# A change to a kernel

A Trainium2 kernel in raw Bass. Each change is traced through the code before it is run; then its result is given, and at the end why.

## The inputs

From the reference program:

~~~python
kernel_name = 'mk_conv_seq_d1_conv_nhwc192_r4_ff4c45'
~~~

The reference program's inputs, by name, type and shape:

~~~text
x: float32 [16, 56, 56, 48]
L0_conv_norm1_g: float32 [48]
L0_conv_norm1_b: float32 [48]
L0_conv_qkv_w: float32 [48, 144]
L0_conv_qkv_b: float32 [144]
L0_conv_rpb_table: float32 [169, 6]
L0_conv_proj_w: float32 [48, 48]
L0_conv_proj_b: float32 [48]
L0_conv_norm2_g: float32 [48]
L0_conv_norm2_b: float32 [48]
L0_conv_fc1_w: float32 [48, 192]
L0_conv_fc1_b: float32 [192]
L0_conv_fc2_w: float32 [192, 48]
L0_conv_fc2_b: float32 [48]
~~~

## The kernel

This version passes the check below. Parts that the changes do not touch are left out, as marked.

~~~python
import numpy as np
import concourse.bass as bass
from concourse import mybir
from contextlib import ExitStack
B, H, W, C = 16, 56, 56, 48
WS, SS, NH = 7, 3, 6
N = WS * WS
HD = C // NH
HID = 4 * C
NWX = W // WS
EPS = 1e-5
UW = 16
UNITS = B * (H // WS) * NWX // UW
EDGE = UNITS - UNITS // (H // WS)
TOK = UW * N
CH = 7
PT = TOK // CH
HALF = TOK // 2
PAIRS = UW // 2
G, HP = 2, 3
GP = 64
AP_ = GP + N
FULL = 128
KQ = 32
KD = HP * HD
MROW = KQ + KD
HEADS = HP * G
LOW = HD * HEADS
ROWS = LOW + HD * HEADS
TROW = ROWS
HL = 2 * C + 1
COLS = HP * N
CP = HD + 1
# ... lines 34 to 42 left out
WV = 2 * FULL
WF1 = WV + C
WF1B = WF1 + FULL
WP = WF1B + 2 * FULL
WCOLS = WP + C
HTOK = 4 * PT
GW = HTOK + FULL - PT
WPS = WCOLS
YW = C + 1
EARLY = 7
LATE = UNITS - 5
DEEP = 4
# ... lines 55 to 60 stand in the diff
          (slice(KROWS + 19, KROWS + 20), 0, slice(LOW, LOW + 1)))
def exists(u):
    return not isinstance(u, int) or 0 <= u < UNITS
def done(u):
    return min(max(u + 1, 0), UNITS) if isinstance(u, int) else u + 1
def wait(engine, semaphore, value):
    if not (isinstance(value, int) and value <= 0):
        engine.wait_ge(semaphore, value)
# ... lines 69 to 72 left out
def swin_block_kernel(nc, x, weights, gains, shifts, w2, b2, rpb, headrow_d, grow_d, maskt, ident, onescol, out):
    f32, f16, bf16 = mybir.dt.float32, mybir.dt.float16, mybir.dt.bfloat16
    ALU, ACT, AX = mybir.AluOpType, mybir.ActivationFunctionType, mybir.AxisListType
    ctx = ExitStack()
    with ctx:
        def sb(name, shape, dt, within=ctx):
            return within.enter_context(nc.sbuf_tensor(name, shape, dt))
        def sem(name):
            return ctx.enter_context(nc.semaphore(name))
        xres_all = sb("xres", [AP_, UNITS, CH * C], f32)
        xres = xres_all[0:PT, :, :]
        nmean = sb("nmean", [PT, UNITS, CH], f32)
        nmean2 = sb("nmean2", [PT, UNITS, CH], f32)
        sqsum2 = sb("sqsum2", [PT, UNITS, CH], f32)
        rstd2 = sb("rstd2", [PT, UNITS, CH], f32)
        early, middle, last = slice(0, EARLY), slice(EARLY, LATE), slice(LATE, UNITS)
        xc = [sb(f"xc{i}", [PT, CH, C], f32) for i in range(2)]
        sq = sb("sq", [PT, CH, C], f32)
        ssum = sb("ssum", [PT, CH], f32)
        sqsum = sb("sqsum", [PT, CH], f32)
        var = sb("var", [PT, CH], f32)
        rstd = sb("rstd", [PT, CH], f32)
# ... lines 95 to 103 stand in the diff
        wh = sb("wh", [HL, WCOLS + 1], f16)
        wl = sb("wl", [HL, WCOLS + 1], f16)
        w2h = sb("w2h", [128, 3, C], f16)
        w2l = sb("w2l", [128, 3, C], f16)
        b2t = sb("b2t", [PT, C], f32)
        b2r = sb("b2r", [1, 2, CH, C], f16)
        ones = sb("ones", [1, FULL], f16)
        idt = sb("idt", [FULL, FULL], f16)
# ... lines 112 to 114 left out
        psT = aux.bitcast(f16)
        psM = banks[2].bitcast(f16)[:, 6 * FULL:6 * FULL + AP_]
        s_x = [sem(f"x_loaded{i}") for i in range(2)]
        s_const = sem("weights_loaded")
        s_tabs = sem("tables_loaded")
        s_prep = sem("weights_prepared")
# ... lines 121 to 139 left out
        s_klow = sem("k_low_ready")
# ... lines 141 to 148 left out
        s_sb = sem("score_operands_ready")
        s_tb = [sem(f"tscore_operands_ready{i}") for i in range(2)]
        s_qg = sem("q_blocks_ready")
        s_kg = [sem(f"k_blocks_of_group{g}_ready") for g in range(G)]
        s_kz = sem("k_groups_cleared")
# ... lines 154 to 161 stand in the diff
        s_s = sem("scores_full")
        s_max = sem("rowmax_ready")
        s_m16 = sem("m16_ready")
        s_mtp = sem("m_transposed")
        s_mT = sem("mT_ready")
# ... lines 167 to 190 left out
        s_hT = [sem(f"mlp_x_transposed{i}") for i in range(DEEP)]
# ... lines 192 to 197 left out
        NCONST, NTABS, NZERO = 16 * 5, 16 * 6, 16 * 6
# ... lines 199 to 211 left out
        def mlp_centre(pool, u, par):
            wait(pool, s_mxn, done(u - 2))
            nc.gpsimd.tensor_tensor(xc[par][:, :, :], x_of(u), spread(of_unit(nmean2, u)), ALU.add).then_inc(s_mxc, 1)
        def mlp_scale(pool, u, par):
            pool.wait_ge(s_mxc, done(u))
            wait(pool, s_mlo, done(u - 2))
# ... lines 218 to 232 left out
        def spread(column):
            return column.unsqueeze(2).to_broadcast([PT, CH, C])
        def ln_sum(dve, u, n):
            wait(dve, s_mean, n - 1)
# ... lines 237 to 240 left out
        def ln_centre(pool, u, par, n):
            wait(pool, s_xn, n - 2)
# ... lines 243 to 245 left out
        def ln_square(act, par, n):
            wait(act, s_sqsum, n - 1)
            act.wait_ge(s_xc, n)
            nc.scalar.activation(sq[:, :, :], xc[par][:, :, :], ACT.Square).then_inc(s_sq, 1)
        def ln_sum_squares(dve, n):
            dve.wait_ge(s_sq, n)
            wait(dve, s_var, n - 1)
# ... lines 253 to 257 left out
        def ln_rsqrt(pool, n):
            wait(pool, s_xn, n - 1)
            pool.wait_ge(s_var, n)
            nc.gpsimd.tensor_tensor(rstd[:, :], var[:, :], mhalf[:, :], ALU.pow).then_inc(s_pow, 1)
        def ln_scale(pool, par, n):
            wait(pool, s_xlo, n - 1)
            pool.wait_ge(s_pow, n + 1)
            nc.gpsimd.tensor_tensor(xn[:, :, :], xc[par][:, :, :], rstd[:, :].unsqueeze(2).to_broadcast([PT, CH, C]),
                                    ALU.mult).then_inc(s_xn, 1)
        def ln_high(act, n):
            act.wait_ge(s_xn, n)
            wait(act, s_xtp, n - 1)
# ... lines 270 to 274 left out
        def x_transposes(pe, n):
            pe.wait_ge(s_xlo, n)
            for c in range(CH):
                i = nc.tensor.transpose(psT[:, c * PT:(c + 1) * PT], xtok[:, c, :], idt[0:PT, 0:PT])
            i.then_inc(s_xtp, 1)
        actx = ExitStack()
        ctx.enter_context(actx)
        def sba(name, shape, dt):
# ... lines 283 to 292 stand in the diff
        bs_h = sba("bs_h", [AP_, 4, COLS], f16)
        bt_h = sba("bt_h", [AP_, 4, COLS], f16)
        bt_l = sba("bt_l", [AP_, 4, COLS], f16)
# ... lines 296 to 302 stand in the diff
        QAB = [sba(f"QAB{i}", [FULL, 2, UW, N], f16) for i in range(2)]
        KA = [sba(f"KA{i}", [FULL, UW, N], f16) for i in range(2)]
        KM = sba("KM", [FULL, UW, N], f16)
        QAg = [sba(f"QAg{i}", [FULL, UW, G, GP], f16) for i in range(2)]
        KAh = [sba(f"KAh{i}", [FULL, HP, UW, N], f16) for i in range(2)]
        KAg = [sba(f"KAg{i}", [FULL, UW, G, GP], f16) for i in range(2)]
        Qh = [sba(f"Qh{i}", [FULL, 2, HP, UW, N], f16) for i in range(2)]
        Vn = [sba(f"Vn{i}", [FULL, 2, G, PAIRS * HP, CP], f16) for i in range(2)]
        Vb = [sba(f"Vb{i}", [FULL, 2, 2, G, PAIRS * HP * CP], f16) for i in range(2)]
        rowmax = sba("rowmax", [AP_, UW, HP], f32)
        m16 = sba("m16", [AP_, FULL], f16)
        mT = sba("mT", [HP * UW, AP_], f16)
        p32 = [sba(f"p32_{i}", [AP_, HP, 2, GP], f32) for i in range(4)]
        pl = [sba(f"pl{i}", [AP_, HP, 2, GP], f16) for i in range(4)]
        rsum = sba("rsum", [AP_, 2, 4 * HP, G], f32)
        on = sba("on", [AP_, PAIRS, C], f32)
        otok = sba("otok", [AP_, PAIRS, FULL], f16)
        OT = sba("OT", [HL, TOK + FULL - PT], f16)
        xc2 = sba("xc2", [PT, CH, C], f32)
        sq2 = sba("sq2", [PT, CH, C], f32)
        def p_high(p):
            return p32[p % 4][:, :, :, :].bitcast(bf16)[:, :, :, 1::2]
        def attention_phase(e, step, weights, tables):
            step(-3, 1, False)
            step(-2, 0, False)
            if weights:
                weights()
            if tables:
                tables()
            for t in range(-1, 5):
                step(t, t % 2, False)
            with e.Fori(5, EDGE - 2, 2) as i:
                step(i, 1, False)
                step(i + 1, 0, False)
            for t in range(EDGE - 1, EDGE + 2):
                step(t, t % 2, False)
            with e.Fori(EDGE + 2, UNITS - 5, 2) as i:
                step(i, 0, True)
                step(i + 1, 1, True)
            for t in range(UNITS - 4, UNITS + 5):
                step(t, t % 2, True)
        def wrapped(u, late):
            return u >= EDGE if isinstance(u, int) else late
        block = actx.enter_context(nc.Block())
        @block.sync
        def _(sp):
            def load(u, par):
                wait(sp, s_x[par], 8 * (u - par))
                sp.dma_start(xres[:, bass.ds(u, 1), :], x[bass.ds(u, 1), :, :].rearrange("u p n -> p u n")).then_inc(s_x[par], 16)
            load(0, 0)
            sp.dma_start(w32[0:2 * C], weights[0:2 * C]).then_inc(s_const, 16)
            sp.dma_start(w32[2 * C:HL], weights[2 * C:HL]).then_inc(s_const, 16)
            load(1, 1)
            for dst, src in ((rpb32[0:PT], rpb[0:PT]), (rpb32[PT:AP_], rpb[PT:AP_]), (mask32[0:PT], maskt[0:PT]),
                             (mask32[PT:AP_], maskt[PT:AP_]), (w2f[:], w2), (b2t[:], b2)):
                sp.dma_start(dst, src).then_inc(s_tabs, 16)
            def clear_blocks():
                sp.wait_ge(s_vz, 1)
                zeros = KAh[1][:, :, :, :].rearrange("p a w n -> p (a w n)")
                for k in Qh:
                    for level in range(2):
                        sp.dma_start(k[:, level, :, :, :].rearrange("p a w n -> p (a w n)"), zeros).then_inc(s_zero, 16)
                for k in Vb:
                    flat = k[:, :, :, :, :].rearrange("p l w g n -> p (l w g n)")
                    sp.dma_start(flat, zeros[:, 0:8 * PAIRS * HP * CP]).then_inc(s_zero, 16)
# ... lines 368 to 387 stand in the diff
                             KAg[par][0:LOW, :, :, :].rearrange("p w g n -> p (w g n)")).then_inc(s_kb[par], 16)
            def step(t, par, late):
                new = 1 - par
                if isinstance(t, int) and t == 0:
                    sp.wait_ge(s_zero, NZERO)
                    sp.wait_ge(s_expanded, 1)
# ... lines 394 to 400 stand in the diff
                        sp.dma_start(Qh[new][TROW + g:TROW + g + 1, 1, :, :, :].rearrange("o a w n -> o (a w) n"),
                                     mT[:, g * GP:g * GP + N]).then_inc(s_mrow, 16)
                if exists(t + 1):
                    sp.wait_ge(s_klow, 2 * done(t + 1))
                    for hp in range(HP):
                        sp.dma_start(KAh[new][hp:ROWS:HP, hp, :, :], KA[new][hp:ROWS:HP, :, :]).then_inc(s_sb, 16)
                if exists(t):
                    if not exists(t + 1):
                        sp.wait_ge(s_qlow, 2 * done(t))
# ... lines 410 to 421 stand in the diff
                    for w in range(2):
                        for g in range(G):
# ... lines 424 to 440 stand in the diff
                    load(t + 5, new)
                if isinstance(t, int) and t == EDGE + 1:
                    load(t + 6, par)
                if isinstance(t, int) and UNITS + 2 <= t < UNITS + 2 + FRONT:
                    u = t - UNITS - 2
# ... lines 446 to 452 stand in the diff
            pool.wait_ge(s_pow, 1)
            for k in KAh:
                i = nc.gpsimd.memset(k[:, :, :, :], 0.0)
            i.then_inc(s_vz, 1)
            def step(t, par, late):
# ... lines 458 to 464 left out
                    low(t - 2, 3)
                    low(t - 2, 4)
                if exists(t + 2):
                    ln_rsqrt(pool, t + 3)
                if exists(t - 2):
# ... lines 470 to 475 stand in the diff
                if exists(t - 1):
                    low(t - 1, 0)
                if exists(t + 3):
                    ln_centre(pool, t + 3, 1 - par, t + 4)
                if exists(t - 1):
                    low(t - 1, 1)
                    low(t - 1, 2)
                if exists(t - 4):
                    pool.wait_ge(s_xres, done(t - 4))
                    wait(pool, s_sq2, done(t - 5))
                    nc.gpsimd.tensor_tensor(xc2[:, :, :], x_of(t - 4), spread(of_unit(nmean2, t - 4)), ALU.add).then_inc(s_xc2, 1)
                if isinstance(t, int) and t == UNITS + 1:
# ... lines 488 to 493 left out
                if isinstance(t, int) and t == UNITS + 1:
# ... lines 495 to 497 left out
            def prepare_tables():
                chain = [0]
                def link(i):
                    chain[0] += 1
                    i.then_inc(s_tlink, 1)
                    pool.wait_ge(s_tlink, chain[0])
                pool.wait_ge(s_scaled, 1)
                bias = [rpb32[:, k:k + 1, :].to_broadcast([AP_, 4, COLS]) for k in range(2)]
                nc.gpsimd.tensor_tensor(bs_h[:, :, :], mask32[:, :, :], bias[0], ALU.add)
# ... lines 507 to 513 stand in the diff
                act.dma_start(dst[:], src).then_inc(s_const, 16)
            def step(t, par, late):
                new = 1 - par
                def k_high(j):
                    act.wait_ge(s_kfull, 2 * (t + 1) + j + 1)
                    wait(act, s_klow, 2 * t + j + 1)
                    nc.scalar.activation(KM[:, 8 * j:8 * j + 8, :], lin[:, 0:HALF].rearrange("p (w n) -> p w n", n=N),
                                         ACT.Copy, scale=lorow[:, 0:1]).then_inc(s_khigh, 1)
                def q_high(j):
                    src = (aux, lin)[j][:, 0:HALF].rearrange("p (w n) -> p w n", n=N)
                    act.wait_ge(s_qfull, 2 * (t + 1) + j + 1)
                    if j == 0:
                        wait(act, s_qg, done(t - 1))
                        if exists(t - 1):
                            act.wait_ge(s_tb[new], blocks_of(t - 1, new))
                    nc.scalar.activation(QAB[new][:, 0, 8 * j:8 * j + 8, :], src, ACT.Copy,
# ... lines 530 to 537 left out
                def exp(u, p):
                    act.wait_ge(s_st, PAIRS * u + p + 1)
                    wait(act, s_pv, PAIRS * u + p - 3)
                    src = st[p % 2][0:AP_, 0:2 * COLS].rearrange("p (w a n) -> p w a n", w=2, n=N)
                    nc.scalar.activation(p32[p % 4][:, :, :, 0:N].rearrange("p a w n -> p w a n"), src, ACT.Exp,
                                         scale=1.0 / SB).then_inc(s_exp, 1)
                if exists(t - 2):
                    exp(t - 2, 4)
# ... lines 546 to 551 stand in the diff
                    act.wait_ge(s_otp, done(t - 3))
                    nc.scalar.activation(OT[:, 0:TOK].rearrange("p (w n) -> p w n", n=N),
                                         psT[0:HL, :].rearrange("p (w n) -> p w n", n=GP)[:, :, 0:N],
                                         ACT.Copy).then_inc(s_OT, 1)
                if exists(t - 5):
                    act.wait_ge(s_xc2, done(t - 5))
                    wait(act, s_sqsum2, done(t - 6))
# ... lines 559 to 565 left out
                if isinstance(t, int) and t == UNITS + 1:
                    act.wait_ge(s_var2, 1)
                    deviation(slice(0, LATE)).then_inc(s_std2, 1)
                if exists(t):
                    wait(act, s_st, PAIRS * done(t - 2))
                    act.wait_ge(s_klow, 2 * done(t))
                    nc.scalar.activation(KAg[par][0:KROWS, :, 0, 0:N], KA[par][0:KROWS, :, :], ACT.Copy,
                                         scale=grow[0:KROWS, 0:1]).then_inc(s_kg[0], 1)
# ... lines 574 to 579 left out
                if exists(t):
                    nc.scalar.activation(KAg[par][0:KROWS, :, 1, 0:N], KA[par][0:KROWS, :, :], ACT.Copy,
                                         scale=grow[0:KROWS, 1:2]).then_inc(s_kg[1], 1)
# ... lines 583 to 598 left out
                    nc.scalar.activation(otok[:, :, 0:C], on[:, :, :], ACT.Copy).then_inc(s_ohi, 1)
                if exists(t + 1):
                    v_high()
                if exists(t + 3):
                    ln_square(act, new, t + 4)
# ... lines 604 to 615 stand in the diff
            nc.tensor.matmul(banks[0][0:HL, 0:WF1], shift[:, 0, :], w32[0:C, 0:WF1], start=True, stop=True).then_inc(s_prep_p, 1)
            nc.tensor.matmul(banks[6][0:HL, 0:WP - WF1], shift[:, 1, :], w32[0:C, WF1:WP], start=True, stop=True)\
              .then_inc(s_prep_p, 1)
            def step(t, par, late):
                new = 1 - par
# ... lines 621 to 624 left out
                def k_piece(j):
                    if j == 0:
                        pe.wait_ge(s_xT, done(t + 1))
                        wait(pe, s_xres, done(t - 4))
                        if not exists(t - 4):
                            wait(pe, s_qlow, 2 * done(t))
# ... lines 631 to 633 left out
                def q_piece(j):
                    if j == 0:
                        wait(pe, s_OT, done(t - 3))
                        if not exists(t - 3):
                            wait(pe, s_vlow, done(t))
# ... lines 639 to 641 left out
                def v_piece():
# ... lines 643 to 646 left out
                    for p in range(PAIRS):
                        tok = xT[new][:, 2 * p:2 * p + 2, :].rearrange("p w n -> p (w n)")
                        dst = aux[:, 0:PAIRS * C].rearrange("p (g a n) -> p g a n", g=G, n=HP * HD)[:, :, p, :]
                        nc.tensor.matmul(dst, tok, wh[:, WV:WV + C].rearrange("p (g n) -> p g n", g=G), start=True, stop=False)
                        i = nc.tensor.matmul(dst, tok, wl[:, WV:WV + C].rearrange("p (g n) -> p g n", g=G), start=False, stop=True)
                    i.then_inc(s_vfull, 1)
                def out_piece():
                    pe.wait_ge(s_OT, done(t - 3))
                    wait(pe, s_qlow, 2 * done(t + 1))
                    if not exists(t + 1):
                        wait(pe, s_xres, done(t - 4))
                    for c in range(CH):
                        tok = OT[:, c * PT:c * PT + FULL]
                        dst = lin[:, c * YW:(c + 1) * YW]
                        nc.tensor.matmul(dst, tok, wh[:, WP:WP + YW], start=True, stop=False)
                        i = nc.tensor.matmul(dst, tok, wl[:, WP:WP + YW], start=False, stop=True)
                    i.then_inc(s_out, 1)
                def bias_pair(bank, table, in_last_strip, p, start):
                    kind = 2 * in_last_strip
                    if p % 4 == 3:
                        src = table[:, kind:kind + 2, :]
                    else:
                        src = table[:, kind:kind + 1, :].to_broadcast([AP_, 2, COLS])
                    nc.tensor.matmul(bank[:, 0:2 * COLS].rearrange("p (w n) -> p w n", w=2), idt[0:AP_, :], src,
                                     start=start, stop=False, skip_group_check=True)
                def scores(u, upar, p):
                    bank = sc[:, p % 2, :]
                    if p == 0 and isinstance(u, int) and u == 0:
                        pe.wait_ge(s_tables, 1)
                    if p == 0:
                        pe.wait_ge(s_sb, 16 * HP * done(u))
                        pe.wait_ge(s_qg, done(u))
                    if p % 2 == 0:
                        wait(pe, s_max, PAIRS // 2 * u + p // 2)
                    bias_pair(bank, bs_h, wrapped(u, late), p, True)
                    for w in range(2):
                        i = nc.tensor.matmul(bank[:, w * COLS:(w + 1) * COLS],
                                             QAg[upar][:, 2 * p + w, :, :].rearrange("p g n -> p (g n)"),
                                             KAh[upar][:, :, 2 * p + w, :], start=False, stop=True, skip_group_check=True)
                    i.then_inc(s_s, 1)
                def t_scores(u, upar, p):
                    bank = st[p % 2]
                    if p == 0:
                        pe.wait_ge(s_tb[upar], blocks_of(u, upar))
                        for g in range(G):
# ... lines 692 to 699 stand in the diff
                        for level in range(2):
                            i = nc.tensor.matmul(bank[:, w * COLS:(w + 1) * COLS],
                                                 (KAg, KB)[level][upar][:, 2 * p + w, :, :].rearrange("p g n -> p (g n)"),
                                                 Qh[upar][:, level, :, 2 * p + w, :], start=False, stop=True, skip_group_check=True)
                    i.then_inc(s_st, 1)
                def pv(u, upar, p):
                    pe.wait_ge(s_pl, PAIRS * u + p + 1)
                    if p == 0:
                        pe.wait_ge(s_vb[upar], v_blocks_of(u, upar))
                    if p % 4 == 0:
                        wait(pe, s_norm, 2 * (u - 1) + p // 4 + 1)
                    for hp in range(HP):
                        at = (p % 4 * HP + hp) * 2 * G * CP
                        dst = po[p // 4][:, at:at + 2 * G * CP].rearrange("p (w g d) -> p w g d", w=2, g=G)
                        for k, (pr, level) in enumerate(((p_high(p), 0), (p_high(p), 1), (pl[p % 4], 0))):
                            v = Vb[upar][0:AP_, level, :, :, (p * HP + hp) * CP:(p * HP + hp + 1) * CP]
                            i = nc.tensor.matmul(dst, pr[:, hp, :, :].rearrange("p w n -> p (w n)"), v,
                                                 start=(k == 0), stop=(k == 2))
                    i.then_inc(s_pv, 1)
                if isinstance(t, int) and t == 2:
                    pe.wait_ge(s_prep, 2)
                if exists(t - 1):
                    pe.wait_ge(s_m16, done(t - 1))
# ... lines 723 to 728 stand in the diff
                        pe.wait_ge(s_vlow, done(t))
                    else:
                        wait(pe, s_OT, done(t - 4))
# ... lines 732 to 740 stand in the diff
                if exists(t):
                    scores(t, par, 2)
                    scores(t, par, 3)
                if exists(t + 1):
                    k_piece(1)
# ... lines 746 to 748 left out
                if exists(t):
                    scores(t, par, 4)
                    scores(t, par, 5)
# ... lines 752 to 758 left out
                if exists(t):
                    scores(t, par, 6)
                if exists(t + 1):
                    q_piece(1)
                if exists(t):
                    scores(t, par, 7)
# ... lines 765 to 781 left out
                if exists(t - 1):
                    t_scores(t - 1, new, 4)
                    t_scores(t - 1, new, 5)
                    pv(t - 1, new, 1)
                if exists(t + 1):
# ... lines 787 to 792 stand in the diff
        @block.vector
        def _(dve):
            chain = [0]
            def link(i):
                chain[0] += 1
                i.then_inc(s_link, 1)
                dve.wait_ge(s_link, chain[0])
            for k in (*QAg, *KAg):
                i = nc.vector.memset(k[:, :, :, :], 0.0)
            i.then_inc(s_kz, 1)
# ... lines 803 to 807 left out
            def clear_values():
                for k in Vn:
                    link(nc.vector.memset(k[:, :, :, :, HD:CP], 0.0))
                    for w in range(2):
                        nc.vector.memset(k[w * GP:w * GP + N, 0, :, :, HD:CP], SV / SO)
            def clear_outputs():
# ... lines 814 to 817 left out
                for k in pl:
                    nc.vector.memset(k[:, :, :, N:GP], 1.0)
                nc.vector.memset(m16[:, :], 0.0)
                nc.vector.memset(rowmax[:, :, :], 0.0)
                for k in p32:
                    nc.vector.memset(k[:, :, :, N:GP], 1.0)
            def expand_low(strip, part):
                rows = low_rows[strip].rearrange("p a (i w) n -> p a i w n", i=2)
                if part < HP:
                    return nc.vector.tensor_copy(rows[:, part, :, 0:NWX - 1, :],
                                                 bt_l[:, 2 * strip, part * N:(part + 1) * N].unsqueeze(1).unsqueeze(1)
                                                 .to_broadcast([AP_, 2, NWX - 1, N]))
                return nc.vector.tensor_copy(rows[:, :, :, NWX - 1, :],
                                             bt_l[:, 2 * strip + 1, :].rearrange("p (a n) -> p a n", n=N).unsqueeze(2)
                                             .to_broadcast([AP_, HP, 2, N]))
            flat = "p w n -> p (w n)"
            def step(t, par, late):
                new = 1 - par
                def k_low(j):
                    piece = slice(8 * j, 8 * j + 8)
                    dve.wait_ge(s_khigh, 2 * (t + 1) + j + 1)
                    if j == 0:
                        for g in range(G):
                            wait(dve, s_kg[g], done(t - 1))
                        wait(dve, s_sb, 16 * HP * done(t - 1))
# ... lines 843 to 845 left out
                def q_low(j):
                    piece = slice(8 * j, 8 * j + 8)
                    dve.wait_ge(s_qhigh, 2 * (t + 1) + j + 1)
                    nc.vector.scalar_tensor_tensor(QAB[new][0:LOW, 1, piece, :],
                                                   (aux, lin)[j][0:LOW, 0:HALF].rearrange("p (w n) -> p w n", n=N),
                                                   SQ / (SX * SWT), QAB[new][0:LOW, 0, piece, :],
# ... lines 852 to 859 left out
                def block(dst, src, g):
                    return nc.vector.tensor_scalar(dst[:, :, g, 0:N], src, grow[:, g:g + 1], None, ALU.mult)
                def rmax(p):
                    dve.wait_ge(s_s, PAIRS * t + p + 2)
                    if p == 0:
                        wait(dve, s_m16, done(t - 1))
                    nc.vector.tensor_reduce(rowmax[:, 2 * p:2 * p + 4, :].rearrange("p (k w) a -> p k (w a)", k=2),
                                            sc[0:AP_, :, 0:2 * COLS].rearrange("p k (a n) -> p k a n", n=N),
                                            AX.X, ALU.max).then_inc(s_max, 1)
                def invert_sums(b):
                    dve.wait_ge(s_pv, PAIRS * (t - 2) + 4 * b + 4)
                    sums = po[b][0:AP_, 0:4 * HP * 2 * G * CP].rearrange("p (a w g d) -> p a w g d", w=2, g=G, d=CP)[:, :, 0, :, HD]
                    nc.vector.reciprocal(rsum[:, b, :, :], sums).then_inc(s_rsum, 1)
                def normalize(b):
                    dve.wait_ge(s_rsum, 2 * (t - 2) + b + 1)
                    for w in range(2):
                        r = slice(w * GP, w * GP + N)
                        o = po[b][r, 0:4 * HP * 2 * G * CP].rearrange("p (a w g d) -> p a w g d", w=2, g=G, d=CP)[:, :, w, :, :]
                        dst = on[r, 4 * b:4 * b + 4, :].rearrange("p a (h g d) -> p (a h) g d", g=G, d=HD)
                        rs = rsum[r, b, :, :]
                        i = nc.vector.tensor_tensor(dst, o[:, :, :, 0:HD], rs.unsqueeze(3).to_broadcast([N, 4 * HP, G, HD]),
                                                    ALU.mult)
                    i.then_inc(s_norm, 1)
                if isinstance(t, int) and t == UNITS + 1:
                    dve.wait_ge(s_sqsum2, LATE)
                    half_variance(slice(0, LATE)).then_inc(s_var2, 1)
                if exists(t - 1):
                    dve.wait_ge(s_mtp, done(t - 1))
                    wait(dve, s_mrow, 16 * G * done(t - 2))
                    nc.vector.tensor_copy(mT[:, :], psM[0:HP * UW, :]).then_inc(s_mT, 1)
                if exists(t + 2):
                    ln_sum_squares(dve, t + 3)
                if isinstance(t, int) and t == -2:
                    clear_outputs()
                    scale_weights()
                if exists(t):
# ... lines 896 to 906 stand in the diff
                    k_low(1)
                if exists(t - 2):
                    invert_sums(0)
                if exists(t):
                    rmax(4)
# ... lines 912 to 914 left out
                if exists(t - 2):
                    wait(dve, s_olo, done(t - 3))
                    normalize(0)
                if isinstance(t, int) and t == UNITS:
# ... lines 919 to 922 left out
                    b2 = b2t[0:1, :].unsqueeze(1).to_broadcast([1, CH, C])
# ... lines 924 to 927 left out
                if isinstance(t, int) and t == -1:
# ... lines 929 to 934 left out
                if exists(t):
                    rmax(6)
# ... lines 937 to 941 left out
                if exists(t + 1):
                    wait(dve, s_s, PAIRS * done(t - 1))
# ... lines 944 to 947 left out
                if exists(t):
                    dve.wait_ge(s_max, PAIRS // 2 * done(t))
                    nc.vector.tensor_scalar(m16[:, 0:HP * UW].rearrange("p (a w) -> p a w", a=HP),
                                            rowmax[:, :, :].rearrange("p w a -> p a w"), -1.0 / SM, LOGP * SB / SM,
                                            ALU.mult, ALU.add).then_inc(s_m16, 1)
                if exists(t - 3):
                    dve.wait_ge(s_out, done(t - 3))
                    y = lin[0:PT, 0:CH * YW].rearrange("p (c n) -> p c n", n=YW)
# ... lines 956 to 959 left out
                if isinstance(t, int) and t == UNITS + 1:
                    dve.wait_ge(s_std2, 1)
                    link(invert_deviation(early))
                    link(square_times_variance(nc.vector, early, link))
                    refined(early).then_inc(s_rstd2, 1)
                if isinstance(t, int) and UNITS + 2 <= t < UNITS + 2 + FRONT:
                    mlp_low(dve, t - UNITS - 2, t - UNITS - 2)
                if isinstance(t, int) and t == -1:
# ... lines 968 to 970 left out
                if isinstance(t, int) and t == 0:
                    prepare_late_weights()
                if isinstance(t, int) and 0 < t <= HP:
                    expand_low(1, t - 1)
                if isinstance(t, int) and t == HP + 1:
                    expand_low(1, HP).then_inc(s_expanded, 1)
            row = w32[2 * C:HL, :]
            def scale_weights():
                link(nc.vector.memset(wqkv[:, 0:WV], 0.0))
                nc.vector.memset(wqkv[2 * C:HL, WK + TROW:WK + TROW + G], SM / SQ)
                dve.wait_ge(s_const, NCONST)
                link(nc.vector.tensor_reduce(lorow[:, :], idt[:, LOW:ROWS], AX.X, ALU.add))
                nc.vector.tensor_scalar(lorow[:, :], lorow[:, :], SQ / (SX * SWT), None, ALU.mult)
                for g in range(G):
                    nc.vector.tensor_reduce(grow[:, g:g + 1], idt[:, g:FULL:G], AX.X, ALU.add)
                dve.wait_ge(s_prep_p, 2)
                link(nc.vector.tensor_tensor(row[:, 0:WF1], row[:, 0:WF1], banks[0][2 * C:HL, 0:WF1], ALU.add))
                link(nc.vector.tensor_scalar(w32[0:2 * C, 0:WF1], w32[0:2 * C, 0:WF1], gain[:, 0:1], None, ALU.mult))
                link(nc.vector.tensor_scalar(w32[:, WQ:WQ + FULL], w32[:, WQ:WQ + FULL], float(HD ** -0.5), None, ALU.mult))
            def prepare_weights():
                for j in range(HEADS):
                    at = j % G * KQ + j % HP * HD
                    for half in range(2):
                        first = half * LOW + j
                        nc.vector.tensor_copy(wqkv[:, WQ:WV].rearrange("p (a n) -> p a n", a=2)
                                              [:, :, first:first + HEADS * (HD - 1) + 1:HEADS],
                                              w32[:, WQ:WV].rearrange("p (a n) -> p a n", a=2)[:, :, at:at + HD])
# ... lines 998 to 1001 left out
                link(nc.vector.tensor_scalar(wh[:, WQ:WF1], wqkv[:, :], SWT, None, ALU.mult))
                nc.vector.scalar_tensor_tensor(wl[:, WQ:WF1], wqkv[:, :], SWT, wh[:, WQ:WF1],
                                               ALU.mult, ALU.subtract).then_inc(s_prep, 1)
            def prepare_late_weights():
                link(nc.vector.tensor_tensor(row[:, WF1:WP], row[:, WF1:WP], banks[6][2 * C:HL, 0:WP - WF1], ALU.add))
                link(nc.vector.tensor_scalar(w32[0:2 * C, WF1:WP], w32[0:2 * C, WF1:WP], gain[:, 1:2], None, ALU.mult))
                link(nc.vector.tensor_scalar(wh[:, WF1:WCOLS], w32[:, WF1:WCOLS], SWT, None, ALU.mult))
                link(nc.vector.scalar_tensor_tensor(wl[:, WF1:WCOLS], w32[:, WF1:WCOLS], SWT, wh[:, WF1:WCOLS],
# ... lines 1010 to 1016 left out
                link(nc.vector.tensor_scalar(w2h[:, :, :], w2f[:, :, :], SWT, None, ALU.mult))
                nc.vector.scalar_tensor_tensor(w2l[:, :, :].rearrange(f), w2f[:, :, :].rearrange(f), SWT,
                                               w2h[:, :, :].rearrange(f), ALU.mult, ALU.subtract).then_inc(s_prep, 1)
            attention_phase(dve, step, prepare_weights, None)
        actx.close()
        gel = [sb(f"gel{i}", [128, 3, GW], f32) for i in range(2)]
        gl = [sb(f"gl{i}", [128, 3, GW], f16) for i in range(2)]
        ybuf = [sb(f"ybuf{i}", [PT, CH * C], f32) for i in range(2)]
        def fresh(u):
            return exists(u) and not (isinstance(u, int) and u < FRONT)
# ... lines 1027 to 1030 left out
        def hT_landed(u, slot):
            return 16 // DEEP * (u - slot) + 16
# ... lines 1033 to 1042 left out
        def _(sp):
            def step(t, slot):
# ... lines 1045 to 1057 left out
        def _(pool):
            def step(t, slot):
# ... lines 1060 to 1078 left out
        def _(act):
            def step(t, slot):
                par = slot % 2
                def gelu(k):
# ... lines 1083 to 1085 left out
                    if k == 0:
                        wait(act, s_y, t - 1)
# ... lines 1088 to 1104 left out
        def _(pe):
            def step(t, slot):
                par = slot % 2
                if exists(t):
                    pe.wait_ge(s_hT[slot], hT_landed(t, slot))
                    wait(pe, s_g, 3 * (t - 1))
                    for k in range(2):
                        lo, hi = (0, HTOK) if k == 0 else (HTOK, TOK)
                        dst = banks[3 * par + k][:, 0:hi - lo]
                        nc.tensor.matmul(dst, wh[:, WF1:WF1 + FULL], hT_of(slot, lo, hi), start=True, stop=False)
                        nc.tensor.matmul(dst, wl[:, WF1:WF1 + FULL], hT_of(slot, lo, hi), start=False, stop=True).then_inc(s_h, 1)
# ... lines 1116 to 1122 left out
                if exists(t - 1):
# ... lines 1124 to 1126 left out
                    wait(pe, s_yo, t - 2)
# ... lines 1128 to 1132 left out
                    for c in range(CH):
                        k, at = c // 4, (c % 4) * PT
                        dst = banks[7 - par][:, c * C:(c + 1) * C]
# ... lines 1136 to 1143 left out
        def _(dve):
# ... lines 1145 to 1151 left out
            def step(t, slot):
# ... lines 1153 to 1174 left out
                if exists(t - 1):
                    dve.wait_ge(s_y, done(t - 1))
                    wait(dve, s_store[1 - par], 8 * (t - 1 - (1 - par)))
# ... lines 1178 to 1194 left out
    for k, at in enumerate((WQ, WK)):
# ... lines 1196 to 1207 left out
def _position_bias(table):
    i = np.arange(N)
    r, c = i // WS, i % WS
    at = (r[:, None] - r[None, :] + WS - 1) * (2 * WS - 1) + (c[:, None] - c[None, :] + WS - 1)
    out = np.zeros((AP_, 2, HP, N), np.float32)
    for g in range(G):
        for hp in range(HP):
# ... lines 1215 to 1240 left out
        for hp in range(HP):
# ... lines 1242 to 1273 left out
~~~

## The check

Each version is built for the chip and then run in the instruction-level simulator with its race detector on. The run must end, and the outputs must be finite and agree with the reference within bounds. A version can fail by a data race, a semaphore race, a deadlock, NaN or inf, wrong values, a read of memory that it has not written, or a refusal by the build. The simulator fills memory that was never written with NaN and refuses most reads of bytes that still belong to an earlier tile.

## Change 1, to the kernel above

~~~diff
--- before.py
+++ after.py
@@ -55,6 +55,7 @@
 FRONT = 2
 KROWS = TROW + G
 BLR = HP * UW * N
+KB_AT = 2 * (WCOLS + WF1)
 PLACES = ((slice(LOW, ROWS), 1, slice(0, LOW)), (slice(KROWS, FULL), 1, slice(GP, GP + FULL - KROWS)),
           (slice(KROWS, KROWS + 16), 0, slice(GP + FULL - KROWS, GP + FULL - KROWS + 16)),
           (slice(KROWS + 16, KROWS + 19), 0, slice(GP + FULL - KROWS + 16, AP_)),
@@ -95,9 +96,9 @@
         mhalf = sb("mhalf", [PT, CH], f32)
         xn = sb("xn", [PT, CH, C], f32)
         xtok = sb("xtok", [PT, CH, FULL], f16)
-        hT_flat = sb("hT_all", [FULL, 4 * UW * FULL // 2], f16)
+        hT_flat = sb("hT_all", [FULL, KB_AT + UW * FULL], f16)
         hT_all = hT_flat[:, 0:DEEP * CH * PT].rearrange("p (d n) -> p d n", d=DEEP)
-        htok_all = sb("htok_all", [PT + 1, DEEP - 1, CH * FULL], f16)
+        htok_all = sb("htok_all", [FULL, DEEP - 1, CH * FULL], f16)
         hT = [hT_all[:, i, :].rearrange("p (c n) -> p c n", n=PT) for i in range(DEEP)]
         htok = [xtok, *(htok_all[0:PT, i, :].rearrange("p (c n) -> p c n", n=FULL) for i in range(DEEP - 1))]
         mxn = [xn, sq]
@@ -154,8 +155,9 @@
         s_kb = [sem(f"second_k_blocks_ready{i}") for i in range(2)]
         s_expanded = sem("bias_low_expanded")
         s_saved = sem("last_strip_bias_saved")
-        s_rows = sem("bias_low_rows_placed")
-        s_ident = sem("identity_rows_placed")
+        s_rowq = sem("bias_low_rows_in_q_placed")
+        s_rows = [sem(f"bias_low_rows_in_blocks_placed{i}") for i in range(2)]
+        s_ident = [sem(f"identity_rows_placed{i}") for i in range(2)]
         s_vz = sem("k_blocks_cleared")
         s_zero = sem("q_and_v_blocks_cleared")
         s_vb = [sem(f"v_blocks_ready{i}") for i in range(2)]
@@ -283,10 +285,10 @@
             return sb(name, shape, dt, actx)
         room = hT_all[:, :, :].rearrange("p d n -> p (d n)").bitcast(f32)
         w32, wqkv = room[0:HL, 0:WCOLS], room[0:HL, WCOLS:WCOLS + WF1]
-        AT = WCOLS + WF1
-        w2f = room[:, AT:AT + 3 * C].rearrange("p (k n) -> p k n", n=C)
-        rpb32 = room[0:AP_, AT + 3 * C:AT + 3 * C + 2 * COLS].rearrange("p (k n) -> p k n", n=COLS)
-        mask32 = htok_all[:, :, :].rearrange("p d n -> p (d n)").bitcast(f32)[0:AP_, 0:4 * COLS].rearrange("p (k n) -> p k n", n=COLS)
+        tables32 = htok_all[:, :, :].rearrange("p d n -> p (d n)").bitcast(f32)
+        mask32 = tables32[0:AP_, 0:4 * COLS].rearrange("p (k n) -> p k n", n=COLS)
+        rpb32 = tables32[0:AP_, 4 * COLS:6 * COLS].rearrange("p (k n) -> p k n", n=COLS)
+        w2f = tables32[:, 6 * COLS:6 * COLS + 3 * C].rearrange("p (k n) -> p k n", n=C)
         gain = sba("gain", [2 * C, 2], f32)
         shift = sba("shift", [C, 2, HL], f32)
         wpsum = sba("wpsum", [HL, 1], f32)
@@ -296,7 +298,7 @@
         lorow = sba("lorow", [FULL, 1], f32)
         grow = sba("grow", [FULL, G], f32)
         xT = [sba(f"xT{i}", [HL, UW, GP], f16) for i in range(2)]
-        KB = [hT_flat[:, i * UW * FULL:(i + 1) * UW * FULL].rearrange("p (w g n) -> p w g n", g=G, n=GP) for i in range(2)]
+        KB = [hT_flat[:, at:at + UW * FULL].rearrange("p (w g n) -> p w g n", g=G, n=GP) for at in (KB_AT, 0)]
         low_rows = [xres_all[:, UNITS - 8 + 4 * i:UNITS - 4 + 4 * i, :].rearrange("p u c -> p (u c)").bitcast(f16)[:, 0:BLR]
                     .rearrange("p (a w n) -> p a w n", a=HP, n=N) for i in range(2)]
         strip_rows = nc.dram_tensor("strip_rows", (AP_, BLR), f16, kind="Internal").ap()
@@ -368,20 +370,29 @@
             def place_in_q(par, rows):
                 for hp in range(HP):
                     sp.dma_start(QAB[par][LOW + hp:ROWS:HP, 1, :, :].rearrange("p w n -> p (w n)"),
-                                 rows[hp:LOW:HP, hp * UW * N:(hp + 1) * UW * N]).then_inc(s_rows, 16)
+                                 rows[hp:LOW:HP, hp * UW * N:(hp + 1) * UW * N]).then_inc(s_rowq, 16)
             def place_in_blocks(par, rows):
-                for dst, level, src in PLACES:
-                    sp.dma_start(Qh[par][dst, level, :, :, :].rearrange("p a w n -> p (a w n)"), rows[src, :]).then_inc(s_rows, 16)
-            PLACED = 16 * (HP + len(PLACES))
-            def place_identity():
+                for hp, others in ((0, slice(1, 3)), (1, slice(0, 3, 2)), (2, slice(0, 2))):
+                    src = rows[hp:LOW:HP, :].rearrange("p (a m) -> p a m", a=HP)[:, others, :]
+                    sp.dma_start(Qh[par][LOW + hp:ROWS:HP, 1, others, :, :].rearrange("p a w n -> p a (w n)"), src)\
+                      .then_inc(s_rows[par], 16)
+                for dst, level, src in PLACES[1:]:
+                    sp.dma_start(Qh[par][dst, level, :, :, :].rearrange("p a w n -> p (a w n)"), rows[src, :]).then_inc(s_rows[par], 16)
+            def place_identity(par, level):
+                for dst, at, src in PLACES:
+                    if at == level:
+                        n = dst.stop - dst.start
+                        sp.dma_start((KAg, KB)[level][par][dst, :, :, :].rearrange("p w g n -> p w (g n)"),
+                                     idt[src, :].unsqueeze(1).to_broadcast([n, UW, FULL])).then_inc(s_ident[par], 16)
+            def place_constants(par):
+                sp.dma_start(KB[par][TROW:KROWS, :, :, :].rearrange("p w g n -> p (w g n)"),
+                             KAg[par][TROW:KROWS, :, :, :].rearrange("p w g n -> p (w g n)")).then_inc(s_ident[par], 16)
+            def place_identities():
+                sp.wait_ge(s_kz, 1)
+                sp.wait_ge(s_const, NCONST)
                 for par in range(2):
-                    for dst, level, src in PLACES:
-                        k = (KAg, KB)[level][par]
-                        n = dst.stop - dst.start
-                        sp.dma_start(k[dst, :, :, :].rearrange("p w g n -> p w (g n)"),
-                                     idt[src, :].unsqueeze(1).to_broadcast([n, UW, FULL])).then_inc(s_ident, 16)
-                    sp.dma_start(KB[par][TROW:KROWS, :, :, :].rearrange("p w g n -> p (w g n)"),
-                                 KAg[0][TROW:KROWS, :, :, :].rearrange("p w g n -> p (w g n)")).then_inc(s_ident, 16)
+                    place_identity(par, 0)
+                place_identity(0, 1)
             def second_block(u, par):
                 sp.wait_ge(s_kg[1], done(u))
                 sp.dma_start(KB[par][0:LOW, :, :, :].rearrange("p w g n -> p (w g n)"),
@@ -394,7 +405,6 @@
                     early = low_rows[0].rearrange("p a w n -> p (a w n)")
                     for k in range(2):
                         place_in_q(k, early)
-                        place_in_blocks(k, early)
                 if exists(t - 1):
                     sp.wait_ge(s_mT, done(t - 1))
                     for g in range(G):
@@ -410,12 +420,13 @@
                         sp.wait_ge(s_vlow, done(t))
                     wait(sp, s_st, PAIRS * done(t - 2))
                     if isinstance(t, int) and t == 0:
-                        sp.wait_ge(s_rows, 2 * PLACED)
+                        sp.wait_ge(s_rowq, 16 * 2 * HP)
                     if isinstance(t, int) and EDGE <= t < EDGE + 2:
-                        place_in_blocks(par, strip_rows)
-                        sp.wait_ge(s_rows, (3 + t - EDGE) * PLACED)
+                        sp.wait_ge(s_rowq, 16 * HP * (3 + t - EDGE))
                     for hp in range(HP):
                         sp.dma_start(Qh[par][hp:ROWS:HP, :, hp, :, :], QAB[par][hp:ROWS:HP, :, :, :]).then_inc(s_tb[par], 16)
+                    if isinstance(t, int) and t == 1:
+                        sp.wait_ge(s_prep, 2)
                     if not (isinstance(t, int) and t == 0):
                         second_block(t, par)
                     wait(sp, s_pv, PAIRS * done(t - 2))
@@ -424,17 +435,22 @@
                             sp.dma_start(Vb[par][g * GP:(g + 1) * GP, :, w, g, :],
                                          Vn[par][w * GP:(w + 1) * GP, :, g, :, :].rearrange("p l a d -> p l (a d)"))\
                               .then_inc(s_vb[par], 16)
-                if isinstance(t, int) and t == 0:
-                    sp.wait_ge(s_kz, 1)
-                    sp.wait_ge(s_prep, 2)
-                    sp.wait_ge(s_kg[1], 1)
-                    place_identity()
-                    second_block(t, par)
+                if isinstance(t, int) and 0 <= t < 2:
+                    if t == 0:
+                        second_block(t, par)
+                    else:
+                        place_identity(par, 1)
+                    place_constants(par)
+                    place_in_blocks(par, low_rows[0].rearrange("p a w n -> p (a w n)"))
                 if isinstance(t, int) and t == 4:
                     sp.wait_ge(s_expanded, 2)
-                    sp.dma_start(strip_rows, low_rows[1].rearrange("p a w n -> p (a w n)")).then_inc(s_saved, 16)
+                    saved = low_rows[1].rearrange("p a w n -> p (a w n)")
+                    sp.dma_start(strip_rows[0:PT], saved[0:PT, :]).then_inc(s_saved, 16)
+                    sp.dma_start(strip_rows[PT:AP_], saved[PT:AP_, :]).then_inc(s_saved, 16)
+                if isinstance(t, int) and EDGE <= t < EDGE + 2:
+                    place_in_blocks(par, strip_rows)
                 if isinstance(t, int) and EDGE - 1 <= t < EDGE + 1:
-                    sp.wait_ge(s_saved, 16)
+                    sp.wait_ge(s_saved, 32)
                     sp.wait_ge(s_tb[new], blocks_of(t - 1, new))
                     place_in_q(new, strip_rows)
                 if exists(t + 5) and not late:
@@ -446,7 +462,7 @@
                     sp.wait_ge(s_st, PAIRS * UNITS)
                     sp.wait_ge(s_mlo, done(u))
                     mlp_transpose(sp, u)
-            attention_phase(sp, step, clear_blocks, None)
+            attention_phase(sp, step, clear_blocks, place_identities)
         @block.gpsimd
         def _(pool):
             nc.gpsimd.memset(mhalf[:, :], -0.5).then_inc(s_pow, 1)
@@ -470,6 +486,8 @@
                     low(t - 2, 5)
                 if exists(t + 2):
                     ln_scale(pool, par, t + 3)
+                if isinstance(t, int) and t == -2:
+                    prepare_tables()
                 if exists(t - 2):
                     low(t - 2, 6)
                     low(t - 2, 7)
@@ -507,7 +525,7 @@
                 link(nc.gpsimd.tensor_tensor(bt_h[:, :, :], mask32[:, :, :], bias[1], ALU.add))
                 link(nc.gpsimd.tensor_tensor(mask32[:, :, :], mask32[:, :, :], bias[1], ALU.add))
                 nc.gpsimd.tensor_tensor(bt_l[:, :, :], mask32[:, :, :], bt_h[:, :, :], ALU.subtract).then_inc(s_tables, 1)
-            attention_phase(pool, step, None, prepare_tables)
+            attention_phase(pool, step, None, None)
         @block.scalar
         def _(act):
             for dst, src in ((shift, shifts), (gain, gains), (idt, ident)):
@@ -546,6 +564,8 @@
                     exp(t - 2, 5)
                 if exists(t + 2):
                     ln_variance_scalar(act, t + 3)
+                if isinstance(t, int) and t == -2:
+                    scale_tables()
                 if exists(t + 1):
                     k_high(0)
                 if exists(t - 3):
@@ -604,12 +624,13 @@
                 if isinstance(t, int) and t == UNITS + 2:
                     for u in range(FRONT):
                         mlp_high(act, u, u)
-            def tables():
+            def scale_tables():
                 act.wait_ge(s_tabs, NTABS)
                 nc.scalar.activation(mask32[:, :, :], mask32[:, :, :], ACT.Copy, scale=SB)
                 nc.scalar.activation(rpb32[:, :, :], rpb32[:, :, :], ACT.Copy, scale=SB).then_inc(s_scaled, 1)
+            def weights():
                 act.wait_ge(s_prep, 1)
-            attention_phase(act, step, None, tables)
+            attention_phase(act, step, weights, None)
         @block.tensor
         def _(pe):
             pe.wait_ge(s_const, NCONST)
@@ -692,8 +713,9 @@
                             pe.wait_ge(s_kg[g], done(u))
                         pe.wait_ge(s_mrow, 16 * G * done(u))
                         pe.wait_ge(s_kb[upar], 8 * (u - upar) + 16)
-                        if isinstance(u, int) and u == 0:
-                            pe.wait_ge(s_ident, 2 * 16 * (len(PLACES) + 1))
+                        if isinstance(u, int) and (0 <= u < 2 or u == EDGE):
+                            pe.wait_ge(s_ident[upar], 16 * (len(PLACES) + 1))
+                            pe.wait_ge(s_rows[upar], 16 * (HP + len(PLACES) - 1) * (1 + u // EDGE))
                     wait(pe, s_exp, PAIRS * u + p - 1)
                     bias_pair(bank, bt_h, wrapped(u, late), p, True)
                     for w in range(2):
@@ -723,6 +745,9 @@
                     nc.tensor.transpose(psM, m16[:, :], idt[0:AP_, 0:AP_]).then_inc(s_mtp, 1)
                 if exists(t + 1):
                     k_piece(0)
+                if exists(t):
+                    wait(pe, s_mT, done(t - 1))
+                    scores(t, par, 1)
                 if exists(t - 3):
                     pe.wait_ge(s_olo, done(t - 3))
                     if exists(t):
@@ -732,9 +757,6 @@
                     for k in range(PAIRS):
                         i = nc.tensor.transpose(psT[:, k * FULL:k * FULL + AP_], otok[:, k, :], idt[0:AP_, 0:AP_])
                     i.then_inc(s_otp, 1)
-                if exists(t):
-                    wait(pe, s_mT, done(t - 1))
-                    scores(t, par, 1)
                 if exists(t - 2):
                     t_scores(t - 2, par, 6)
                     pv(t - 2, par, 3)
@@ -787,6 +809,8 @@
                     scores(t + 1, new, 0)
                 if exists(t - 1):
                     pv(t - 1, new, 2)
+                if isinstance(t, int) and t == EDGE + 1:
+                    pe.wait_ge(s_rows[par], 2 * 16 * (HP + len(PLACES) - 1))
             def tables():
                 pe.wait_ge(s_prep, 1)
             attention_phase(pe, step, None, tables)
@@ -896,11 +920,11 @@
                     rmax(0)
                 if exists(t + 1):
                     k_low(0)
-                if exists(t):
-                    rmax(2)
                 if exists(t + 3):
                     dve.wait_ge(s_x[new], 8 * (t + 3 - new) + 16)
                     ln_sum(dve, t + 3, t + 4)
+                if exists(t):
+                    rmax(2)
                 if isinstance(t, int) and t == -3:
                     clear_tokens()
                 if exists(t + 1):
~~~

### Trace

1. Hunks in order.
 - `KB_AT = 2 * (WCOLS + WF1)` is new.
 - `hT_flat` is resized, and `htok_all` gets FULL partitions.
 - `s_rows` and `s_ident` become per-parity lists, and `s_rowq` is added.
 - `rpb32` and `w2f` move into `htok_all`.
 - `KB` gets new offsets.
 - SP: `place_in_blocks`, the identity and constant DMAs and the strip save are split and moved.
 - `prepare_tables` (Pool) and `scale_tables` (ScalarE) move into step -2; ScalarE keeps `s_prep` as `weights`.
 - PE: new waits, and `scores(t, par, 1)` moves earlier.
 - VectorE: `ln_sum` goes before `rmax(2)`.

2. Sizes. WCOLS = 688+48 = 736 and WF1 = 304, so KB_AT = 2080. `hT_flat` is 2080+2048 = 4128 f16 wide against 4096 before, which is 64 bytes more. Summed from the printed tensors, the permanent ones reach about 119,700 bytes per partition and the attention ones about 92,300, so about 212,030 against about 212,800. Padding of small tensors to 32 bytes adds about 260, giving about 212,300. It fits. Three more semaphores are taken.

3. Aliases. `w32` and `wqkv` cover f32 0:1040, which is f16 0:2080. KB[0] is 2080:4128, disjoint from both. KB[1] is 0:2048, on top of both. In `htok_all` (1344 f32), the masks take 0:588, `rpb32` 588:882 and `w2f` 882:1026. `w2f` needs 128 partitions, which FULL supplies. Its reader is `prepare_late_weights` at VectorE t=0, while the printed `htok` users come near t=UNITS. The body of `clear_tokens` is left out, so nothing is claimed about it.

4. Is KB[1] written while `w32` is still read? At t=1 SP does `sp.wait_ge(s_prep, 2)` before `second_block`, `place_identity(1, 1)` and `place_constants(1)`. The second increment of `s_prep` ends `prepare_late_weights`, the last printed reader of `w32`. PE's opening reads end with `s_prep_p`, for which VectorE waits earlier. The wait is in front of all three writers, so this closes.

5. Identity counts. PLACES has five entries, two of level 1 and three of level 0. `place_identities` gives parity 0 five DMAs and parity 1 three. `place_constants(0)` at t=0 makes six. At t=1 two identities and one constant make six. PE waits `16 * (len(PLACES) + 1)` = 96 on each, which is exactly everything issued. KB rows 0:48, 48:96, 96:98 and 98:128 are then all written. KAg's clear is covered by `s_kz`, and `idt` by `s_const` at 80.

6. Can `place_constants` read KAg too early or too late? `second_block(u, par)` waits `s_kg[1]` at done(u), and it precedes the constants at both t=0 and t=1. The next overwrite is at ScalarE t=2 after `wait(act, s_st, PAIRS * done(t - 2))`. Those t_scores waited for `s_ident`, so the read has finished.

7. Row counts. `place_in_q` issues three DMAs. Two calls at t=0 give 96, matching `16 * 2 * HP`. The call at t=55 gives 144, waited at t=56 as 48·3. The call at t=56 gives 192, waited at t=57. `place_in_blocks` issues 3+4 = 7, so 112. PE waits 112 for u=0 and 1, and 224 for u=56. u=57 runs inside the Fori, and the test in `t_scores` takes only 0, 1 and `EDGE`; the wait `2 * 16 * 7` on `s_rows[par]` at the end of t=57 (par 1) precedes it. Each threshold is the full issued total, which the Trainium skill demands for DMA completion on up to 16 engines.

8. Do the rows collide with the QAB copies? The copy writes `Qh[par][hp:ROWS:HP, :, hp]`; the new DMAs write only `others`, {1,2}, {0,2} and {0,1}, so the diagonal blocks are disjoint. Source row hp+3k lands in 48+hp+3k, as the old PLACES[0] did. The m rows are 96 and 97, and the other places start at 98. The SP wait on `s_zero` at t=0 orders the clear. At t=56 and 57 the earlier `wait(sp, s_st, PAIRS * done(t - 2))` in the same step protects the old readers.

9. `low_rows[0]` lies over x units 56..59, and load 56 is issued at t=51. By then SP has waited on `s_st` for units 0 and 1, whose t_scores waited on `s_rows`. `low_rows[1]` starts at unit 60, loaded at t=55 after `s_saved` 32. Two save DMAs give 32. The partition split 0:112 and 112:113 covers all 113 rows.

10. Deadlock of the table move. Pool at -2 waits `s_scaled`. ScalarE reaches `scale_tables` after the variance of unit 0, which needs VectorE's `ln_sum_squares` at the top of its step -2, fed by step -3. Pool's own `ln_rsqrt` and `ln_scale` come before. `s_tabs` 96 comes from six DMAs issued before SP's `clear_blocks`. No cycle appears. The closures are defined before `attention_phase` runs.

11. PE order. `wait(pe, s_mT, done(t - 1))` still precedes `scores(t, par, 1)`, so VectorE's read of `psM` ends before this score write. VectorE's mT copy needs `s_mtp`, issued earlier in this PE step, and `s_mrow` of unit t-2 from SP step t-1; neither needs the output transposes now behind it. `scores` p=1 follows p=0, whose `s_max` wait covers both banks. The s_olo, s_vlow and s_OT waits remain with the transposes.

12. VectorE order. `ln_sum(t+3)` needs load t+3, issued at SP step t-2 (unit 2 at -3, unit 3 at -2). It also waits for the mean numbered n-1, one unit earlier. Neither depends on `rmax(2)` of this step. The end wait of PE step 57 needs SP step 57, which asks for klow(58), s_st(55) and s_pv(55), all coming from PE work issued before that wait.

13. SP's `s_prep` wait at t=1: SP has already waited there for mT of unit 0, a VectorE step 1 event and so after `prepare_late_weights`. It closes with no hold.

14. Forecast: the riskiest new access is KB[1] over the weight buffers, closed by `sp.wait_ge(s_prep, 2)` at t=1. Left-out bodies touching `htok_all` keep some doubt, but no printed line breaks an order or a count. The version should pass.

Verdict before the run: it passes the check (chance of passing: 83 in 100).

### Result

The version passed the check. It also gave the right result on a Trainium2 chip.

## Why change 1 passed

A near version failed with a data race:

~~~text
RaceCondition: Single-core race (core 0)
WRITE(KAg0) without proper synchronization with prior op READ(KAg0) that updates identity_rows_placed1 to 96, but this WRITE only waited on identity_rows_placed1 >= 16. The prior op is SDMA packets on HWDGE queue of SP (qSPDynamicHW) engines 0,1 (#71 on engine 0).
Prior Instruction I-140 :  SP DMACopy out=[dt.float16@hT_all_set+396288:[[4128, 2], [1, 2048]]] in=[dt.float16@KAg0_set+196608:[[2048, 2], [1, 2048]]] queue=qSPDynamicHW mode=Copy oob_is_err=True cce_op=AluOpType.bypass single_packet=False ant_dge_precooked=False  update:S[identity_rows_placed1]+=16
[cut]
~~~

From that version to this one:

~~~diff
--- before.py
+++ after.py
@@ -387,5 +387,5 @@
             def place_constants(par):
                 sp.dma_start(KB[par][TROW:KROWS, :, :, :].rearrange("p w g n -> p (w g n)"),
-                             KAg[0][TROW:KROWS, :, :, :].rearrange("p w g n -> p (w g n)")).then_inc(s_ident[par], 16)
+                             KAg[par][TROW:KROWS, :, :, :].rearrange("p w g n -> p (w g n)")).then_inc(s_ident[par], 16)
             def place_identities():
                 sp.wait_ge(s_kz, 1)
~~~

The near version broke at the source of `place_constants`, which here is `KAg[par][TROW:KROWS, :, :, :]`, rows 96 and 97. ScalarE rewrites rows 0 to 97 of `KAg[par]` every second unit, after `wait(act, s_st, PAIRS * done(t - 2))`, so a reader is safe if the scores counted there waited for it.

The kernel before the change read `KAg[0]` for both parities at t=0, and PE's u=0 waited for all 192 on the single `s_ident`. The change splits `s_ident` by parity and moves the identity and constant rows of KB[1] to t=1. Unit 1 now waits `pe.wait_ge(s_ident[upar], 16 * (len(PLACES) + 1))`, 96 on `s_ident[1]`. ScalarE next writes `KAg[1]` at t=3, behind `s_st` at 16, hence behind that wait.

The near version kept `KAg[0]`. Its t=1 read increments `s_ident[1]`, while `KAg[0]` is rewritten at t=2 behind `s_st` at 8, which covers only unit 0 and `s_ident[0]`. The message agrees: the prior read takes `identity_rows_placed1` to 96, the write had waited only for 16. Its target offset 396288 is 96·4128, row 96 of KB[1]. The writer is cut off; likely it is ScalarE's `KAg[par]` activation at t=2. The rule, that a write must be ordered behind a prior DMA read of the same bytes, comes from the message.

The trace in hindsight. Step 6 decided it: its wait on `s_kg[1]` covers both parities, but its overwrite argument proved only parity 0. Its "The next overwrite is at ScalarE t=2" holds for `KAg[0]`; for `KAg[1]` it is t=3, behind `s_st` at 16 and so `s_ident[1]` at 96. Step 14 named KB[1] over the weights as riskiest; the near run broke at the `KAg` source instead.

The other printed counts recompute: 2080, 1026, 96, 112, 224, 144, 192, 32. Step 2's total, step 4's end of `prepare_late_weights` and step 7's placing of u=57 inside the Fori rest partly on left-out lines. The pass settles for this version that it fits, that no race is flagged there, and that the `clear_tokens` doubt does no harm.

To carry over. When a one-time copy is split by buffer parity with a semaphore per parity, check that each copy's source, and not only its destination, is rewritten only behind the wait on that same parity's semaphore.
